# Reworking the packed path's adjacency check: how zeros are counted on ScalarE, and the columns and comparisons that form the fallback flag

A Trainium2 kernel in raw Bass, reviewed for correctness before it was run.

## The reference

~~~python
import numpy as np
import jax
import jax.numpy as jnp
def _softmax(x, axis=-1):
    return jax.nn.softmax(x, axis=axis)
def _gelu(x):
    return jax.nn.gelu(x, approximate=True)
def _silu(x):
    return jax.nn.silu(x)
def _sigmoid(x):
    return jax.nn.sigmoid(x)
def _layernorm(x, axis=-1, eps=1e-05):
    m = jnp.mean(x, axis=axis, keepdims=True)
    v = jnp.var(x, axis=axis, keepdims=True)
    return (x - m) / jnp.sqrt(v + eps)
def _scatter_add(tgt, idx, src, axis=0):
    return tgt.at[idx].add(src)
def _segment_sum(src, seg, n):
    return jax.ops.segment_sum(src, seg, n)
kernel_name = 'mk_adj_resnorm_d2_adj_r2_7188f0'
def setup_inputs(seed: int=0):
    np.random.seed(seed)
    _w = jnp.asarray
    def _rec_inputs():
        import jax
        import jax.numpy as jnp
        _gk = jax.random.key(seed)
        x = -0.0002037 + 1 * jax.random.normal(jax.random.fold_in(_gk, 1), (5000, 128), jnp.float32)
        _a = jax.random.bernoulli(jax.random.fold_in(_gk, 2), 0.0032, (5000, 5000))
        _a = jnp.logical_or(_a, jnp.swapaxes(_a, -1, -2))
        _a = jnp.logical_or(_a, jnp.eye(5000, dtype=bool))
        _af = _a.astype(jnp.float32)
        adj = _af
        return (x, adj)
    x, adj = _rec_inputs()
    def _L0_gnn_setup():
        import jax, jax.numpy as jnp
        import numpy as np
        N = 5000
        F = 128
        C = 16
        AL = 0.1
        EPS = 1e-12
        key = jax.random.key(seed)
        k1, k2, k3, k4 = jax.random.split(key, 4)
        A = (jax.random.uniform(k1, (N, N)) > 0.99).astype(jnp.float32)
        x = jax.random.normal(k2, (N, F), dtype=jnp.float32)
        h0 = jax.random.normal(k3, (N, F), dtype=jnp.float32)
        labels = jax.random.randint(k4, (N,), 0, C)
        y = jax.nn.one_hot(labels, C, dtype=jnp.float32)
        return {'input': x, 'A': A, 'h0': h0, 'y': y}
    _L0_gnn_all = _L0_gnn_setup()
    _L0_gnn_in = {k: v for k, v in _L0_gnn_all.items() if k in ('h0', 'y')}
    del _L0_gnn_all
    def _L1_gnn_setup():
        import jax, jax.numpy as jnp
        import numpy as np
        N = 3072
        HID = 128
        T = 350
        DENSITY = 0.05
        key = jax.random.key(seed)
        k1, k2, k3, k4, k5, k6 = jax.random.split(key, 6)
        h = jax.random.normal(k1, (N, HID), dtype=jnp.float32)
        a = jax.random.uniform(k2, (N, N), dtype=jnp.float32)
        mask = jax.random.uniform(k3, (N, N)) < DENSITY
        adj = jnp.where(mask, a, 0.0)
        simlar = jax.random.normal(k4, (N, N), dtype=jnp.float32)
        s = 1.0 / np.sqrt(HID)
        W_proj = jax.random.uniform(k5, (HID, HID), minval=-s, maxval=s, dtype=jnp.float32)
        b_proj = jnp.zeros((HID,), dtype=jnp.float32)
        W_gcn = jax.random.uniform(k6, (HID, HID), minval=-s, maxval=s, dtype=jnp.float32)
        b_gcn = jnp.zeros((HID,), dtype=jnp.float32)
        return {'h': h, 'adj': adj, 'simlar': simlar, 'W_proj': W_proj, 'b_proj': b_proj, 'W_gcn': W_gcn, 'b_gcn': b_gcn}
    _L1_gnn_all = _L1_gnn_setup()
    _L1_gnn_in = {k: v for k, v in _L1_gnn_all.items() if k in ('W_proj', 'b_proj', 'W_gcn', 'b_gcn')}
    del _L1_gnn_all
    return {'x': x, 'adj': adj, 'L0_gnn_h0': _L0_gnn_in['h0'], 'L0_gnn_y': _L0_gnn_in['y'], 'L1_gnn_W_proj': _L1_gnn_in['W_proj'], 'L1_gnn_b_proj': _L1_gnn_in['b_proj'], 'L1_gnn_W_gcn': _L1_gnn_in['W_gcn'], 'L1_gnn_b_gcn': _L1_gnn_in['b_gcn']}
def reference(x, adj, L0_gnn_h0, L0_gnn_y, L1_gnn_W_proj, L1_gnn_b_proj, L1_gnn_W_gcn, L1_gnn_b_gcn):
    import jax
    import jax.numpy as jnp
    def _L0_gnn_ref(input, A, h0, y):
        import jax, jax.numpy as jnp
        import numpy as np
        N = 5000
        F = 128
        C = 16
        AL = 0.1
        EPS = 1e-12
        adj = A * (y @ y.T)
        row_l1 = jnp.maximum(jnp.sum(jnp.abs(adj), axis=1, keepdims=True), EPS)
        adj = adj / row_l1
        support = adj @ input
        return (1.0 - AL) * support + AL * h0
    def _L1_gnn_ref(h, adj, simlar, W_proj, b_proj, W_gcn, b_gcn):
        import jax, jax.numpy as jnp
        import numpy as np
        N = 3072
        HID = 128
        T = 350
        DENSITY = 0.05
        sim = jnp.tanh(adj * simlar)
        filt = sim * (adj > 0).astype(sim.dtype)
        vals, idx = jax.lax.top_k(filt, T)
        nnz = jnp.sum(filt != 0, axis=1)
        keep = jnp.arange(T)[None, :] < nnz[:, None]
        rows = jnp.arange(filt.shape[0])[:, None]
        new_adj = jnp.zeros_like(filt).at[rows, idx].set(jnp.where(keep, vals, 0.0))
        h2 = jnp.tanh(h @ W_proj + b_proj)
        feat = jax.nn.relu(new_adj @ (h2 @ W_gcn) + b_gcn)
        return feat
    x = _layernorm(x + _L0_gnn_ref(x, adj, L0_gnn_h0, L0_gnn_y), axis=-1)
    x = _layernorm(x + _L1_gnn_ref(x, adj, adj, L1_gnn_W_proj, L1_gnn_b_proj, L1_gnn_W_gcn, L1_gnn_b_gcn), axis=-1)
    return x
_drawn_inputs = setup_inputs
def setup_inputs(seed=0):
    import zlib
    import numpy as np
    out = dict(_drawn_inputs(seed))
    spreads = {'L1_gnn_b_proj': (0.0, 0.1), 'L1_gnn_b_gcn': (0.0, 0.1)}
    factors = {}
    for name, (base, spread) in spreads.items():
        noise = np.random.default_rng([zlib.crc32(name.encode()), seed]).standard_normal(out[name].shape)
        drawn = base * np.exp(spread * noise) if base else spread * noise
        out[name] = jnp.asarray(drawn.astype(out[name].dtype))
    for name, factor in factors.items():
        out[name] = (out[name] * factor).astype(out[name].dtype)
    return out
~~~

## The kernel before

This version passed the check below.

Parts that the change does not touch are left out, as marked.

~~~python
from contextlib import ExitStack
import concourse.bass as bass
from concourse import mybir
P = 128
GROUP = 4
TOPK = 350
ALPHA = 0.1
L1_EPS = 1e-12
LN_EPS = 1e-5
TOP_BIT = 29
PER_BIT = 5
STEPS0 = 8
STEPS1 = 14 + PER_BIT * (TOP_BIT + 1)
ALU = mybir.AluOpType
ACT = mybir.ActivationFunctionType
F32 = mybir.dt.float32
BF16 = mybir.dt.bfloat16
I32 = mybir.dt.int32
F16 = mybir.dt.float16
U16 = mybir.dt.uint16
AX = mybir.AxisListType
BITS = 16
ONE_BIT = 14
LOW = 2048.0
HUGE = 3e38
PART_MAX = 32768.0
def packed_path(nc, x, adj, h0, y, w_proj, b_proj, w_gcn, b_gcn, out, flag):
    N, F = x.shape
    C = y.shape[1]
    FULL = N // P
    TAIL = N - FULL * P
    NB = FULL + 1
    LAST = NB - 1
    WORDS = P // BITS
    HB = (NB + 1) // 2
    HALF = [slice(0, HB * P), slice(HB * P, N)]
    PARTS = 2 * F + 1
    LAG = 4
    assert F == P and 0 < TAIL <= WORDS and C == BITS and FULL % 2 == 1 and FULL > LAG
    assert NB * WORDS <= 512
    def rows_of(b):
        return P if not isinstance(b, int) or b < FULL else TAIL
    def at(a, b, m):
        if isinstance(b, int):
            return a[0:m, b, :]
        return a[0:m, bass.ds(b, 1), :].rearrange("p a f -> p (a f)")
    def at_cols(a, b, m, lo, hi):
        if isinstance(b, int):
            return a[0:m, b, lo:hi]
        return a[0:m, bass.ds(b, 1), lo:hi].rearrange("p a f -> p (a f)")
    def row_range(b, m):
        return bass.ds(b * P, m)
    def steps(eng, step, lag):
        first = max(3, lag + 1 - lag % 2)
        for t in range(first):
            step(t, t % 2, t // 2)
        with eng.Fori((first - 1) // 2, (FULL - 1) // 2) as i:
            step(i * 2 + 1, 1, i)
            step(i * 2 + 2, 0, i + 1)
        for t in range(FULL, NB + lag):
            step(t, t % 2, t // 2)
    def valid(b):
        return not isinstance(b, int) or 0 <= b < NB
    with ExitStack() as ctx:
        def sb(name, shape, dt=F32):
            return ctx.enter_context(nc.sbuf_tensor(name, shape, dt))
        def ps(name, shape, dt=F32):
            return ctx.enter_context(nc.psum_tensor(name, shape, dt))
        def sem(name):
            return ctx.enter_context(nc.semaphore(name))
        ident = sb("ident", [P, P])
        ident_b = sb("ident_b", [P, P], BF16)
        pack = sb("pack", [P, WORDS], BF16)
        ones = sb("ones", [P, P])
        consts = sb("consts", [P, 6])
        neg_half, ln_eps, alpha, low_scale, tanh1, half_tanh1 = (consts[:, i:i + 1] for i in range(6))
        wp = sb("wp", [F, F])
        wg = sb("wg", [F, F])
        bp_col = sb("bp_col", [F, 1])
        bg_row = sb("bg_row", [1, F])
        bg_all = sb("bg_all", [P, F])
        y_nat = sb("y_nat", [P, NB, C])
        xs = sb("xs", [P, NB, F])
        x_parts = sb("x_parts", [P, NB, PARTS + 1], F16)
        f_parts = sb("f_parts", [P, NB, PARTS + 1], F16)
        a_words = sb("a_words", [P, NB, NB * WORDS], U16)
        g_words = sb("g_words", [P, NB, NB * WORDS], U16)
        setup = f_parts[:, :, :].rearrange("p b f -> p (b f)").bitcast(BF16)
        y2_t = setup[0:2 * C, 0:N]
        y2 = setup[:, N:N + NB * 2 * C].rearrange("p (b c) -> p b c", b=NB)
        y_halves = setup[:, N + NB * 2 * C:N + 2 * NB * 2 * C].rearrange("p (b c) -> p b c", b=NB)
        y_packed = sb("y_packed", [2 * C, NB * WORDS], BF16)
        a_rows = [[sb(f"a_rows{p}{h}", [P, HB * P]) for h in range(2)] for p in range(2)]
        a_bits = [sb(f"a_bits{h}", [P, HB * P], BF16) for h in range(2)]
        exp_out = sb("exp_out", [P, HB * P], BF16)
        turned = sb("turned", [P, 2, NB, P], U16)
        turned_f = turned[:, :, :, :].bitcast(F16)
        x_rest = turned[:, :, :, :].rearrange("p a b f -> p (a b f)").bitcast(F32)
        same_class = sb("same_class", [P, NB * WORDS], U16)
        h0_rows = [sb(f"h0_rows{p}", [P, F]) for p in range(2)]
        h0_part = sb("h0_part", [P, F])
        xh = [sb(f"xh{p}", [P, F]) for p in range(2)]
        low = [sb(f"low{p}", [P, F]) for p in range(2)]
        total = sb("total", [P, F])
        feat = sb("feat", [P, F])
        z = [sb(f"z{p}", [P, F]) for p in range(2)]
        stats = sb("stats", [P, 6])
        rs = sb("rs", [P, 2])
        mean_var = [sb(f"mean_var{p}", [P, 2]) for p in range(2)]
        var_eps = sb("var_eps", [P, 1])
        rstd = [sb(f"rstd{p}", [P, 1]) for p in range(2)]
        xn = [sb(f"xn{p}", [P, F]) for p in range(2)]
        xn_t = sb("xn_t", [F, P])
        h2_t = sb("h2_t", [F, P])
        f_rest = sb("f_rest", [P, F])
        zeros_in = sb("zeros_in", [P, 2 * NB])
        degree = sb("degree", [P, NB])
        good = sb("good", [P, 12])
        chk = sb("chk", [P, NB])
        chk_is = sb("chk_is", [P, NB])
        words = [ps(f"words{p}", [P, 512]) for p in range(2)]
        acc = [ps(f"acc{p}", [P, 512]) for p in range(2)]
        xnt_acc = ps("xnt_acc", [P, 512])
        proj_acc = ps("proj_acc", [P, 512])
        feat_acc = ps("feat_acc", [P, 512])
        y_turned = [a[0:2 * C, 0:2 * P].bitcast(BF16) for a in (proj_acc, feat_acc)]
        gram = [acc[0], acc[1], xnt_acc, proj_acc]
        s_const = sem("s_const")
        s_in = {n: sem(f"s_in_{n}") for n in ("y", "yt", "x", "xt", "wp", "wg", "bp", "bg")}
        s_cleared = sem("s_cleared")
        s_y = sem("s_y")
        s_yt = sem("s_yt")
        s_yt_sb = sem("s_yt_sb")
        s_yp = sem("s_yp")
        s_yp_sb = sem("s_yp_sb")
        s_gram = sem("s_gram")
        s_gram_act = sem("s_gram_act")
        s_gram_dve = sem("s_gram_dve")
        s_bias = sem("s_bias")
        s_bias_sb = sem("s_bias_sb")
        s_xhigh = sem("s_xhigh")
        s_xrest = sem("s_xrest")
        s_xlow = sem("s_xlow")
        s_rows = [[sem(f"s_rows{p}{h}") for h in range(2)] for p in range(2)]
        s_h0 = [sem(f"s_h0{p}") for p in range(2)]
        s_bits = sem("s_bits")
        s_counted = sem("s_counted")
        s_packed = sem("s_packed")
        s_words = sem("s_words")
        s_masked = sem("s_masked")
        s_unpacked = sem("s_unpacked")
        s_acc = sem("s_acc")
        s_low = sem("s_low")
        s_total = sem("s_total")
        s_h0part = sem("s_h0part")
        s_vareps = sem("s_vareps")
        s_floor = sem("s_floor")
        s_inverse = sem("s_inverse")
        s_z = sem("s_z")
        s_bn = sem("s_bn")
        s_biased = sem("s_biased")
        s_tanh1 = sem("s_tanh1")
        s_half = sem("s_half")
        s_all_good = sem("s_all_good")
        s_xh = sem("s_xh")
        s_stats = sem("s_stats")
        s_rstd = sem("s_rstd")
        s_xn = sem("s_xn")
        s_kept = sem("s_kept")
        s_xnt = sem("s_xnt")
        s_xnt_sb = sem("s_xnt_sb")
        s_proj = sem("s_proj")
        s_h2 = sem("s_h2")
        s_feat = sem("s_feat")
        s_high = sem("s_high")
        s_rest = sem("s_rest")
        s_flow = sem("s_flow")
        s_passed = sem("s_passed")
        s_degree = sem("s_degree")
# ... lines 180 to 194 left out
        def _(sp):
            def load_rows(t, par, pair):
# ... lines 197 to 199 left out
                for h in range(2):
                    if not isinstance(t, int) or t >= 2:
                        sp.wait_ge(s_bits, t * 2 - 3 + h)
                        sp.wait_ge(s_counted, t * 2 - 3 + h)
                    sp.dma_start(a_rows[par][h][0:m, 0:HALF[h].stop - HALF[h].start],
                                 adj[row_range(t, m), HALF[h]]).then_inc(s_rows[par][h], 16)
            def load_h0(t, par, pair):
# ... lines 207 to 236 left out
        def _(pool):
            pool.memset(ident[:, :], 0.0).then_inc(s_const, 1)
            pool.memset(ident_b[:, :], 0.0).then_inc(s_const, 1)
            pool.memset(pack[:, :], 0.0).then_inc(s_const, 1)
            pool.memset(ones[:, :], 1.0).then_inc(s_const, 1)
            for c, v in ((neg_half, -0.5), (ln_eps, LN_EPS), (alpha, ALPHA), (low_scale, LOW)):
                pool.memset(c, v).then_inc(s_const, 1)
# ... lines 244 to 247 left out
            for bit in range(BITS):
                pool.affine_select(out=pack[:, :], in_=pack[:, :], compare_op=ALU.not_equal,
                                   fill=float(1 << bit), base=-bit * WORDS, pattern=[[-1, WORDS]],
                                   channel_multiplier=1).then_inc(s_const, 1)
                pool.wait_ge(s_const, 11 + bit)
# ... lines 253 to 295 left out
        def _(pe):
# ... lines 297 to 308 left out
            for b in range(NB):
                mm = pe.matmul(xnt_acc[0:2 * C, b * WORDS:(b + 1) * WORDS], y_halves[:, b, :],
                               pack[:, :], start=True, stop=True)
            mm.then_inc(s_yp, 1)
            pe.wait_ge(s_in["bg"], 16)
            pe.wait_ge(s_yt_sb, -(-NB // 4))
            pe.matmul(feat_acc[:, 0:F], ones[0:1, :], bg_row[:, :], start=True, stop=True)\
                .then_inc(s_bias, 1)
            pe.wait_ge(s_yp_sb, 1)
            for b in range(NB):
                if b >= 4:
                    pe.wait_ge(s_gram_dve if b % 2 else s_gram_act, b // 2 - 1)
                k = rows_of(b)
                pe.matmul(gram[b % 4][0:k, 0:NB * WORDS], y2_t[:, b * P:b * P + k], y_packed[:, :],
                          start=True, stop=True)\
                    .then_inc(s_gram, 1)
            def pack_rows(t, par, m):
                for h in range(2):
                    pe.wait_ge(s_bits, t * 2 + h + 1)
                    if h == 0 and (not isinstance(t, int) or t >= 2):
                        pe.wait_ge(s_words, t - 1)
                    for b in range(h * HB, HB if h == 0 else NB):
                        k = rows_of(b)
                        c = b * P - HALF[h].start
                        mm = pe.matmul(words[par][0:k, b * WORDS:(b + 1) * WORDS],
                                       a_bits[h][0:m, c:c + k], pack[0:m, :], start=True, stop=True)
                    mm.then_inc(s_packed, 1)
            def multiply(n, par, m, parts):
                pe.wait_ge(s_unpacked, n + 1)
                if not isinstance(n, int) or n >= 2:
                    pe.wait_ge(s_total, n - 1)
                for b in range(NB):
                    k = rows_of(b)
                    mm = pe.matmul(acc[par][0:m, 0:PARTS], turned_f[0:k, par, b, 0:m],
                                   parts[0:k, b, 0:PARTS], start=(b == 0), stop=(b == LAST))
                mm.then_inc(s_acc, 1)
            def step(t, par, pair):
                odd = (par + 1) % 2
                if valid(t - 3):
                    m = rows_of(t - 3)
                    pe.wait_ge(s_xn, t - 2)
                    pe.transpose(xnt_acc[:, 0:m], xn[odd][0:m, :], ident[0:m, 0:m]).then_inc(s_xnt, 1)
                if valid(t):
                    pack_rows(t, par, rows_of(t))
                if valid(t - 3):
                    pe.wait_ge(s_xnt_sb, t - 2)
                    pe.matmul(proj_acc[:, 0:m], wp[:, :], xn_t[:, 0:m], start=True, stop=True)\
                        .then_inc(s_proj, 1)
                if valid(t - 4):
                    m = rows_of(t - 4)
                    pe.wait_ge(s_h2, t - 3)
                    if not isinstance(t, int) or t >= 5:
                        pe.wait_ge(s_rest, t - 4)
                    pe.matmul(feat_acc[0:m, 0:F], h2_t[:, 0:m], wg[:, :], start=True, stop=True)\
                        .then_inc(s_feat, 1)
                if valid(t - 1):
                    multiply(t - 1, odd, rows_of(t - 1), x_parts)
            pe.wait_ge(s_gram_act, NB // 2)
            pe.wait_ge(s_gram_dve, NB // 2)
            pe.wait_ge(s_bias_sb, 1)
            pe.wait_ge(s_cleared, 3)
            pe.wait_ge(s_xlow, 1)
            for n in ("wp", "wg"):
                pe.wait_ge(s_in[n], 16)
            steps(pe, step, LAG)
            pe.wait_ge(s_flow, NB)
            steps(pe, lambda t, par, pair: multiply(t + NB, par, rows_of(t), f_parts), 0)
            pe.wait_ge(s_all_good, 1)
            pe.matmul(feat_acc[0:1, 0:1], good[:, 11:12], ones[:, 0:1], start=True, stop=True)\
                .then_inc(s_sum, 1)
        @block.scalar
        def _(act):
            act.wait_ge(s_const, 8)
            act.activation(tanh1, ones[:, 0:1], ACT.Tanh).then_inc(s_tanh1, 1)
            act.wait_ge(s_cleared, 2)
            for b in range(0, NB, 2):
                copy_gram(lambda o, i: act.activation(o, i, ACT.Copy), act, b)
            act.wait_ge(s_in["x"], 16)
            act.wait_ge(s_in["xt"], 16)
            act.activation(x_parts[:, :, 0:F], xs[:, :, :], ACT.Copy).then_inc(s_xhigh, 1)
            def count_zeros(t, par, pair, h, m):
                act.wait_ge(s_rows[par][h], pair * 16 + 16)
                w = HALF[h].stop - HALF[h].start
                col = zeros_in[0:m, bass.ds(t * 2 + h, 1)]
                act.wait_ge(s_counted, t * 2 + h)
                act.activation(exp_out[0:m, 0:w], a_rows[par][h][0:m, 0:w], ACT.Exp, scale=-HUGE,
                               accum_out=col).then_inc(s_counted, 1)
            def copy_low(n, par, m):
                if not isinstance(n, int) or n >= 2:
                    act.wait_ge(s_total, n - 1)
                act.wait_ge(s_acc, n + 1)
                act.activation(low[par][0:m, :], acc[par][0:m, F:2 * F], ACT.Copy, scale=1.0 / LOW)\
                    .then_inc(s_low, 1)
            def step(t, par, pair):
                odd = (par + 1) % 2
                if valid(t - 3):
                    m3 = rows_of(t - 3)
                    act.wait_ge(s_xnt, t - 2)
                    act.activation(xn_t[:, 0:m3], xnt_acc[:, 0:m3], ACT.Copy).then_inc(s_xnt_sb, 1)
                if valid(t):
                    count_zeros(t, par, pair, 0, rows_of(t))
                if valid(t - 4):
                    m4 = rows_of(t - 4)
                    act.wait_ge(s_feat, t - 3)
                    act.activation(at_cols(f_parts, t - 4, m4, 0, F), feat_acc[0:m4, 0:F], ACT.Copy)\
                        .then_inc(s_high, 1)
                if valid(t - 2):
                    copy_low(t - 2, par, rows_of(t - 2))
                if valid(t - 3):
                    act.wait_ge(s_proj, t - 2)
                    act.activation(h2_t[:, 0:m3], proj_acc[:, 0:m3], ACT.Tanh, bias=bp_col[:, :])\
                        .then_inc(s_h2, 1)
                if valid(t):
                    count_zeros(t, par, pair, 1, rows_of(t))
                    act.wait_ge(s_packed, t * 2 + 2)
                    act.activation(at(a_words, t, P), words[par][:, 0:NB * WORDS], ACT.Copy)\
                        .then_inc(s_words, 1)
            act.wait_ge(s_in["bp"], 16)
            steps(act, step, LAG)
            def step1(t, par, pair):
                m = rows_of(t)
                act.wait_ge(s_acc, t + (NB + 1))
                act.sem_inc(s_passed, 1)
                act.activation(degree[0:m, bass.ds(t, 1)], acc[par][0:m, 2 * F:2 * F + 1], ACT.Copy,
                               scale=0.5).then_inc(s_degree, 1)
                copy_low(t + NB, par, m)
            steps(act, step1, 0)
        @block.vector
        def _(dve):
            dve.memset(y_nat[:, FULL, :], 0.0)
            dve.memset(xs[:, FULL, :], 0.0).then_inc(s_cleared, 1)
            for p in range(2):
                dve.memset(words[p][:, LAST * WORDS:NB * WORDS], 0.0)
            dve.memset(g_words[:, :, LAST * WORDS:NB * WORDS], 0)
            dve.memset(zeros_in[:, :], N / 2)
            dve.memset(degree[:, :], 0.0)
            dve.memset(x_parts[:, :, 2 * F], 1.0)
            dve.memset(y_halves, 0.0).then_inc(s_cleared, 1)
            dve.wait_ge(s_in["y"], 16)
            dve.wait_ge(s_in["yt"], 16)
            dve.wait_ge(s_cleared, 2)
            dve.tensor_copy(y2[:, :, 0:C], y_nat[:, :, :])
            dve.tensor_copy(y2[:, :, C:2 * C], y_nat[:, :, :]).then_inc(s_y, 1)
            dve.tensor_copy(y_halves[0:P // 2, :, 0:C], y_nat[0:P // 2, :, :])
            dve.tensor_copy(y_halves[P // 2:P, :, C:2 * C], y_nat[P // 2:P, :, :]).then_inc(s_y, 1)
            for g in range(-(-NB // 4)):
                dve.wait_ge(s_yt, g + 1)
                w = min((g + 1) * 4 * P, N) - g * 4 * P
                dve.tensor_copy(y2_t[:, g * 4 * P:g * 4 * P + w],
                                y_turned[g % 2][:, 0:w]).then_inc(s_yt_sb, 1)
            dve.wait_ge(s_yp, 1)
            dve.tensor_copy(y_packed[:, :], xnt_acc[0:2 * C, 0:NB * WORDS]).then_inc(s_yp_sb, 1)
            dve.wait_ge(s_bias, 1)
            dve.tensor_copy(bg_all[:, :], feat_acc[:, 0:F]).then_inc(s_bias_sb, 1)
            for b in range(1, NB, 2):
                copy_gram(dve.tensor_copy, dve, b)
# ... lines 465 to 467 left out
            dve.wait_ge(s_xrest, 1)
            dve.tensor_scalar(x_parts[:, :, F:2 * F], x_rest, LOW, None, ALU.mult).then_inc(s_xlow, 1)
            dve.wait_ge(s_xlow, 1)
            dve.wait_ge(s_gram_dve, NB // 2)
# ... lines 472 to 501 left out
            def step(t, par, pair):
# ... lines 503 to 509 left out
                if valid(t):
                    m = rows_of(t)
                    for h in range(2):
                        w = HALF[h].stop - HALF[h].start
                        dve.wait_ge(s_rows[par][h], pair * 16 + 16)
                        if not isinstance(t, int) or t >= 1:
                            dve.wait_ge(s_packed, t * 2 - 1 + h)
                        dve.tensor_scalar(a_bits[h][0:m, 0:w], a_rows[par][h][0:m, 0:w], 1.0, None,
                                          ALU.is_equal).then_inc(s_bits, 1)
                if valid(t - 4):
                    m = rows_of(t - 4)
                    dve.wait_ge(s_high, t - 3)
                    if late:
                        dve.wait_ge(s_flow, t - 4)
                    dve.tensor_tensor(f_rest[0:m, :], feat_acc[0:m, 0:F], at_cols(f_parts, t - 4, m, 0, F),
                                      ALU.subtract).then_inc(s_rest, 1)
                if valid(t - 1):
# ... lines 527 to 539 left out
                    dve.reciprocal(rs[0:m, 1:2], rs[0:m, 0:1]).then_inc(s_inverse, 1)
                    add_low(t - 2, par, m)
                    dve.wait_ge(s_inverse, t - 1)
                    dve.wait_ge(s_xh, t - 1)
                    if not isinstance(t, int) or t >= 4:
                        dve.wait_ge(s_xn, t - 3)
                    dve.scalar_tensor_tensor(z[par][0:m, :], total[0:m, :], rs[0:m, 1:2],
                                             xh[par][0:m, :], ALU.mult, ALU.add).then_inc(s_z, 1)
                    moments(t - 2, par, m)
            steps(dve, step, LAG)
            dve.wait_ge(s_tanh1, 1)
            dve.tensor_scalar(half_tanh1, tanh1, 0.5, None, ALU.mult).then_inc(s_half, 1)
            dve.wait_ge(s_half, 1)
            dve.wait_ge(s_kept, NB)
            dve.wait_ge(s_xnt, NB)
            def step1(t, par, pair):
                odd = (par + 1) % 2
                if valid(t):
                    unpack(t + NB, par, rows_of(t), at(a_words, t, P))
                if valid(t - 2):
                    if not isinstance(t, int) or t >= 4:
                        dve.wait_ge(s_out[par], (pair - 1) * 16)
                    normalize(t + (NB - 2), par, rows_of(t - 2)).then_inc(s_result, 1)
                if valid(t - 1):
                    m = rows_of(t - 1)
                    add_low(t + (NB - 1), odd, m)
                    dve.scalar_tensor_tensor(feat[0:m, :], total[0:m, :], half_tanh1[0:m, :],
                                             bg_all[0:m, :], ALU.mult, ALU.add).then_inc(s_biased, 1)
                    dve.wait_ge(s_biased, t)
                    if not isinstance(t, int) or t >= 3:
                        dve.wait_ge(s_result, t - 2)
                    dve.scalar_tensor_tensor(z[odd][0:m, :], feat[0:m, :], 0.0, at(xs, t - 1, m),
                                             ALU.max, ALU.add).then_inc(s_z, 1)
                    moments(t + (NB - 1), odd, m)
            steps(dve, step1, 2)
            k = [0]
            def done(ins):
                k[0] += 1
                ins.then_inc(s_good, 1)
                dve.wait_ge(s_good, k[0])
            dve.wait_ge(s_degree, NB)
            done(dve.memset(chk[:, 0:6], 0.0))
            for i, op in ((0, ALU.max), (3, ALU.min)):
                done(dve.tensor_reduce(chk[:, i:i + 1], x_parts[:, :, 0:F], AX.XY, op))
                done(dve.tensor_reduce(chk[:, i + 1:i + 2], f_parts[:, 0:FULL, 0:F], AX.XY, op))
                done(dve.tensor_reduce(chk[0:TAIL, i + 2:i + 3], f_parts[0:TAIL, FULL, 0:F], AX.X, op))
            done(dve.tensor_scalar(good[:, 0:3], chk[:, 0:3], PART_MAX, None, ALU.is_le))
            done(dve.tensor_scalar(good[:, 3:6], chk[:, 3:6], -PART_MAX, None, ALU.is_ge))
            done(dve.tensor_reduce(chk[:, :], y_nat[:, :, :], AX.X, ALU.add))
            done(dve.tensor_scalar(chk[:, :], chk[:, :], 1.0, None, ALU.is_le))
            done(dve.tensor_reduce(good[:, 6:7], chk[:, :], AX.X, ALU.min))
            done(dve.scalar_tensor_tensor(y_nat[:, :, :].rearrange("p b c -> p (b c)"),
                                          y_nat[:, :, :].rearrange("p b c -> p (b c)"), 1.0,
                                          y_nat[:, :, :].rearrange("p b c -> p (b c)"),
                                          ALU.is_equal, ALU.is_equal, accum_out=chk[:, 0:1]))
            done(dve.tensor_scalar(good[:, 7:8], chk[:, 0:1], float(NB * C), None, ALU.is_equal))
            zeros_in_2 = zeros_in[:, :].rearrange("p (b h) -> p b h", h=2)
            done(dve.tensor_tensor(chk[:, :], zeros_in_2[:, :, 0], zeros_in_2[:, :, 1], ALU.add))
            done(dve.tensor_tensor(chk[:, :], chk[:, :], degree[:, :], ALU.add))
            for i, (bound, op) in enumerate(((N - 0.25, ALU.is_gt), (N + 0.25, ALU.is_lt))):
                done(dve.tensor_scalar(chk_is[:, :], chk[:, :], bound, None, op))
                done(dve.tensor_reduce(good[:, 8 + i:9 + i], chk_is[:, :], AX.X, ALU.min))
            done(dve.tensor_scalar(chk[:, :], degree[:, :], float(TOPK), None, ALU.is_le))
            done(dve.tensor_reduce(good[:, 10:11], chk[:, :], AX.X, ALU.min))
            done(dve.tensor_reduce(good[:, 11:12], good[:, 0:11], AX.X, ALU.min))
            dve.sem_inc(s_all_good, 1)
            dve.wait_ge(s_sum, 1)
            dve.tensor_scalar(flag[:, :], feat_acc[0:1, 0:1], float(P), None, ALU.not_equal)\
                .then_inc(s_flag, 1)
def general_path(nc, x, adj, h0, y, w_proj, b_proj, w_gcn, b_gcn, out, flag):
    N, F = x.shape
    C = y.shape[1]
    FULL = N // P
    TAIL = N - FULL * P
    NB = FULL + 1
    NG = -(-NB // GROUP)
    assert F == P and 0 < TAIL <= 32
    def rows_of(b):
        return P if b < FULL else TAIL
    def blocks_of(g):
        return range(g * GROUP, min((g + 1) * GROUP, NB))
    def cols_of(g):
        return slice(g * GROUP * P, min((g + 1) * GROUP * P, N))
    with ExitStack() as ctx:
        def sb(name, shape, dt=F32):
            return ctx.enter_context(nc.sbuf_tensor(f"general_{name}", shape, dt))
        def ps(name, shape, dt=F32):
            return ctx.enter_context(nc.psum_tensor(f"general_{name}", shape, dt))
        def sem(name):
            return ctx.enter_context(nc.semaphore(f"general_{name}"))
        ident = sb("ident", [P, P])
        ones = sb("ones", [1, P])
        neg_half = sb("neg_half", [P, 1])
        wp = sb("wp", [F, F])
        wg = sb("wg", [F, F])
        bp_col = sb("bp_col", [F, 1])
        bg_row = sb("bg_row", [1, F])
        bg_all = sb("bg_all", [P, F])
        y_nat = sb("y_nat", [P, NB, C])
        y_t = sb("y_t", [C, N])
        xs = sb("xs", [P, NB, F])
        h0s = sb("h0s", [P, NB, F])
        x1 = sb("x1", [P, NB, F])
        feats = sb("feats", [P, NB, F])
        a_rows = sb("a_rows", [P, N])
        weights = sb("weights", [P, N])
        scratch = sb("scratch", [P, N])
        weights_t = sb("weights_t", [P, NB, P])
        y_block = sb("y_block", [C, P])
        col = sb("col", [P, 16])
        icol = sb("icol", [P, 8], I32)
        stats = sb("stats", [P, 8])
        z = sb("z", [P, F])
        z1 = sb("z1", [P, F])
        xn = sb("xn", [P, F])
        xn_t = sb("xn_t", [F, P])
        h2_t = sb("h2_t", [F, P])
        result = sb("result", [P, F])
        gram = [ps(f"gram{i}", [P, GROUP * P]) for i in range(2)]
        turned = [ps(f"turned{i}", [P, GROUP, P]) for i in range(2)]
        support = ps("support", [P, F])
        small = ps("small", [P, GROUP, P])
        s_const = sem("s_const")
        s_in = [sem(f"s_in{i}") for i in range(9)]
# ... lines 664 to 696 left out
        def _(sp):
            bad = sp.value_load(flag[0:1, 0:1], min_val=0, max_val=1)
            with sp.If(bad != 0):
# ... lines 700 to 709 left out
                def load(t, s, m):
                    sp.wait_ge(s_rows_free, s)
                    sp.dma_start(a_rows[0:m, :], adj[row_range(t, m), :]).then_inc(s_rows, 16)
                def store(t, m):
                    sp.wait_ge(s_result, t + 1)
# ... lines 715 to 725 left out
        def _(pool):
            bad = pool.value_load(flag[0:1, 0:1], min_val=0, max_val=1)
            with pool.If(bad != 0):
                pool.memset(ident[:, :], 0.0).then_inc(s_const, 1)
                pool.memset(ones[:, :], 1.0).then_inc(s_const, 1)
                pool.memset(neg_half[:, :], -0.5).then_inc(s_const, 1)
                pool.wait_ge(s_const, 3)
# ... lines 733 to 743 left out
        def _(pe):
            bad = pe.value_load(flag[0:1, 0:1], min_val=0, max_val=1)
            with pe.If(bad != 0):
# ... lines 747 to 757 left out
                pe.wait_ge(s_setup_dve, NG)
                pe.matmul(small[:, 0, :], ones[:, :], bg_row[:, :], start=True, stop=True)\
                    .then_inc(s_setup_pe, 1)
                pe.wait_ge(s_setup_dve, NG + 1)
                for i in (2, 3, 6, 7):
                    pe.wait_ge(s_in[i], 16)
                def gram_rows(t, m):
                    pe.wait_ge(s_yblock, t + 1)
                    for g in range(NG):
                        c = cols_of(g)
                        pe.wait_ge(s_gram_free, t * NG + (g + 1))
                        pe.matmul(gram[g % 2][0:m, 0:c.stop - c.start], y_block[:, 0:m], y_t[:, c],
                                  start=True, stop=True).then_inc(s_gram, 1)
                def product(s, m, rhs):
                    pe.wait_ge(s_scaled, s + 1)
# ... lines 773 to 785 left out
                def layer0(t, m):
# ... lines 787 to 790 left out
                    pe.wait_ge(s_xnt_sb, t + 1)
                    pe.matmul(small[:, 1, 0:m], wp[:, :], xn_t[:, 0:m], start=True, stop=True)\
                        .then_inc(s_proj, 1)
                    pe.wait_ge(s_h2, t + 1)
                    pe.matmul(small[0:m, 2, :], h2_t[:, 0:m], wg[:, :], start=True, stop=True)\
                        .then_inc(s_feat, 1)
                with pe.Fori(0, FULL) as t:
# ... lines 798 to 804 left out
        def _(act):
            bad = act.value_load(flag[0:1, 0:1], min_val=0, max_val=1)
            with act.If(bad != 0):
# ... lines 808 to 819 left out
                def layer0(t, m):
                    act.wait_ge(s_weighted, t + 1)
                    act.activation(a_rows[0:m, :], weights[0:m, :], ACT.Abs, accum_out=col[0:m, 0:1])\
                        .then_inc(s_rowsum, 1)
                    copy_turned(t, m)
                    act.wait_ge(s_xnt, t + 1)
                    act.activation(xn_t[:, 0:m], small[:, 0, 0:m], ACT.Copy).then_inc(s_xnt_sb, 1)
                    act.wait_ge(s_proj, t + 1)
                    act.activation(h2_t[:, 0:m], small[:, 1, 0:m], ACT.Tanh, bias=bp_col[:, :])\
                        .then_inc(s_h2, 1)
                def layer1(t, m):
                    act.wait_ge(s_rows, t * 16 + 16 * (NB + 1))
                    act.wait_ge(s_support, t + NB)
                    act.activation(weights[0:m, :], a_rows[0:m, :], ACT.Square).then_inc(s_tanh, 1)
                    act.wait_ge(s_tanh, t * 2 + 1)
                    act.activation(weights[0:m, :], weights[0:m, :], ACT.Tanh).then_inc(s_tanh, 1)
# ... lines 836 to 844 left out
        def _(dve):
            bad = dve.value_load(flag[0:1, 0:1], min_val=0, max_val=1)
            with dve.If(bad != 0):
# ... lines 848 to 868 left out
                def layer_norm(s, m, zin, zout):
                    done(dve.bn_stats(stats[0:m, 0:6], zin[0:m, :]))
                    dve.sem_inc(s_passed, 1)
                    done(dve.bn_aggr(col[0:m, 2:4], stats[0:m, 0:6]))
                    dve.tensor_scalar(col[0:m, 4:5], col[0:m, 3:4], LN_EPS, None, ALU.add)\
                        .then_inc(s_var, 1)
                    dve.wait_ge(s_rstd, s + 1)
# ... lines 876 to 881 left out
                def layer0(t, m):
# ... lines 883 to 885 left out
                    for g in range(NG):
                        c = cols_of(g)
                        dve.wait_ge(s_gram, t * NG + (g + 1))
                        dve.tensor_tensor(weights[0:m, c], gram[g % 2][0:m, 0:c.stop - c.start],
                                          a_rows[0:m, c], ALU.mult).then_inc(s_gram_free, 1)
                    dve.wait_ge(s_gram_free, t * NG + (NG + 2))
                    dve.sem_inc(s_weighted, 1)
                    dve.wait_ge(s_rowsum, t + 1)
                    done(dve.tensor_scalar(col[0:m, 1:2], col[0:m, 0:1], L1_EPS, None, ALU.max))
                    done(dve.reciprocal(col[0:m, 1:2], col[0:m, 1:2]))
                    done(dve.tensor_scalar(weights[0:m, :], weights[0:m, :], col[0:m, 1:2], None, ALU.mult))
                    dve.sem_inc(s_scaled, 1)
                    dve.sem_inc(s_rows_free, 1)
# ... lines 899 to 909 left out
                def layer1(t, m):
# ... lines 911 to 913 left out
                    dve.wait_ge(s_tanh, t * 2 + 2)
                    done(dve.scalar_tensor_tensor(weights[0:m, :], a_rows[0:m, :], 0.0, weights[0:m, :],
                                                  ALU.is_gt, ALU.mult))
                    done(dve.memset(thr, 0.0))
                    done(dve.memset(bit, 1 << TOP_BIT))
                    dve.sem_inc(s_passed, 1)
                    start = base[0] + base[1]
                    with dve.Fori(0, TOP_BIT + 1) as i:
                        base[:] = [start + i * PER_BIT, 0]
                        done(dve.tensor_tensor(cand, thr.bitcast(I32), bit, ALU.bitwise_or))
                        done(dve.tensor_scalar(scratch[0:m, :], weights[0:m, :], cand.bitcast(F32), None,
                                               ALU.is_ge, ALU.add, accum_out=n_ge))
                        done(dve.tensor_scalar(mask, n_ge, float(TOPK), None, ALU.is_ge))
                        dve.sem_inc(s_passed, 1)
                        done(dve.copy_predicated(thr.bitcast(I32), mask, cand))
                        done(dve.tensor_scalar(bit, bit, 1, None, ALU.logical_shift_right))
                        assert base[1] == PER_BIT
                    base[:] = [start + PER_BIT * (TOP_BIT + 1), 0]
                    done(dve.tensor_scalar(scratch[0:m, :], weights[0:m, :], thr, None,
                                           ALU.is_gt, ALU.add, accum_out=n_gt))
                    done(dve.tensor_scalar(need, n_gt, -1.0, float(TOPK), ALU.mult, ALU.add))
                    done(dve.tensor_scalar(scratch[0:m, :], weights[0:m, :], thr, None, ALU.is_equal))
                    done(dve.tensor_tensor_scan(a_rows[0:m, :], scratch[0:m, :], scratch[0:m, :], 0.0,
                                                ALU.add, ALU.max))
                    done(dve.scalar_tensor_tensor(scratch[0:m, :], a_rows[0:m, :], need, scratch[0:m, :],
                                                  ALU.is_le, ALU.mult))
                    dve.sem_inc(s_rows_free, 1)
                    done(dve.scalar_tensor_tensor(scratch[0:m, :], weights[0:m, :], thr, scratch[0:m, :],
                                                  ALU.is_gt, ALU.add))
                    done(dve.tensor_tensor(weights[0:m, :], weights[0:m, :], scratch[0:m, :], ALU.mult))
                    dve.sem_inc(s_scaled, 1)
# ... lines 945 to 949 left out
                    layer_norm(t + NB, m, z, result).then_inc(s_result, 1)
                    assert start is not None and base[1] == STEPS1 - 3 - PER_BIT * (TOP_BIT + 1)
                with dve.Fori(0, FULL) as t:
                    layer0(t, P)
# ... lines 954 to 957 left out
def gnn_kernel(nc, x, adj, h0, y, w_proj, b_proj, w_gcn, b_gcn, out):
    with nc.sbuf_tensor("flag", [1, 1], I32) as flag:
        packed_path(nc, x, adj, h0, y, w_proj, b_proj, w_gcn, b_gcn, out, flag)
        general_path(nc, x, adj, h0, y, w_proj, b_proj, w_gcn, b_gcn, out, flag)
_INS = ['x', 'adj', 'L0_gnn_h0', 'L0_gnn_y', 'L1_gnn_W_proj', 'L1_gnn_b_proj', 'L1_gnn_W_gcn', 'L1_gnn_b_gcn']
def kernel(**inputs):
# ... lines 964 to 969 left out
    for name in _INS:
        a = _np.ascontiguousarray(inputs[name])
        arrays[f"in_{name}_dram"] = a
        args.append(nc.dram_tensor(f"in_{name}_dram", a.shape, _mybir.dt.from_np(a.dtype), kind="ExternalInput").ap())
    shape = inputs['x'].shape
    args.append(nc.dram_tensor("out_0_dram", shape, _mybir.dt.from_np(_np.dtype('float32')), kind="ExternalOutput").ap())
# ... lines 976 to 979 left out
~~~

## The change

The packed path is valid only if every adjacency entry is exactly 0 or 1, so it counts the zeros of each row, adds the degree and compares the total with N. The change counts zeros with `Relu(1 - 2^63 * a)` in place of `Exp(-3e38 * a)`. A zero then contributes exactly 1 and a one contributes exactly 0, so the two-sided window around N becomes a single equality. This removes the `chk_is` scratch tensor, one column of `good` and two VectorE instructions from the tail of the path.

~~~diff
--- before.py
+++ after.py
@@ -21,9 +21,9 @@
 AX = mybir.AxisListType
 BITS = 16
 ONE_BIT = 14
 LOW = 2048.0
-HUGE = 3e38
+HUGE = 2.0 ** 63
 PART_MAX = 32768.0
 def packed_path(nc, x, adj, h0, y, w_proj, b_proj, w_gcn, b_gcn, out, flag):
     N, F = x.shape
     C = y.shape[1]
@@ -91,9 +91,9 @@
         y_halves = setup[:, N + NB * 2 * C:N + 2 * NB * 2 * C].rearrange("p (b c) -> p b c", b=NB)
         y_packed = sb("y_packed", [2 * C, NB * WORDS], BF16)
         a_rows = [[sb(f"a_rows{p}{h}", [P, HB * P]) for h in range(2)] for p in range(2)]
         a_bits = [sb(f"a_bits{h}", [P, HB * P], BF16) for h in range(2)]
-        exp_out = sb("exp_out", [P, HB * P], BF16)
+        count_out = sb("count_out", [P, HB * P], BF16)
         turned = sb("turned", [P, 2, NB, P], U16)
         turned_f = turned[:, :, :, :].bitcast(F16)
         x_rest = turned[:, :, :, :].rearrange("p a b f -> p (a b f)").bitcast(F32)
         same_class = sb("same_class", [P, NB * WORDS], U16)
@@ -114,11 +114,10 @@
         h2_t = sb("h2_t", [F, P])
         f_rest = sb("f_rest", [P, F])
         zeros_in = sb("zeros_in", [P, 2 * NB])
         degree = sb("degree", [P, NB])
-        good = sb("good", [P, 12])
+        good = sb("good", [P, 11])
         chk = sb("chk", [P, NB])
-        chk_is = sb("chk_is", [P, NB])
         words = [ps(f"words{p}", [P, 512]) for p in range(2)]
         acc = [ps(f"acc{p}", [P, 512]) for p in range(2)]
         xnt_acc = ps("xnt_acc", [P, 512])
         proj_acc = ps("proj_acc", [P, 512])
@@ -373,9 +372,9 @@
             steps(pe, step, LAG)
             pe.wait_ge(s_flow, NB)
             steps(pe, lambda t, par, pair: multiply(t + NB, par, rows_of(t), f_parts), 0)
             pe.wait_ge(s_all_good, 1)
-            pe.matmul(feat_acc[0:1, 0:1], good[:, 11:12], ones[:, 0:1], start=True, stop=True)\
+            pe.matmul(feat_acc[0:1, 0:1], good[:, 10:11], ones[:, 0:1], start=True, stop=True)\
                 .then_inc(s_sum, 1)
         @block.scalar
         def _(act):
             act.wait_ge(s_const, 8)
@@ -390,9 +389,10 @@
                 act.wait_ge(s_rows[par][h], pair * 16 + 16)
                 w = HALF[h].stop - HALF[h].start
                 col = zeros_in[0:m, bass.ds(t * 2 + h, 1)]
                 act.wait_ge(s_counted, t * 2 + h)
-                act.activation(exp_out[0:m, 0:w], a_rows[par][h][0:m, 0:w], ACT.Exp, scale=-HUGE,
+                act.activation(count_out[0:m, 0:w], a_rows[par][h][0:m, 0:w], ACT.Relu,
+                               bias=ones[0:m, 0:1], scale=-HUGE,
                                accum_out=col).then_inc(s_counted, 1)
             def copy_low(n, par, m):
                 if not isinstance(n, int) or n >= 2:
                     act.wait_ge(s_total, n - 1)
@@ -595,14 +595,13 @@
             done(dve.tensor_scalar(good[:, 7:8], chk[:, 0:1], float(NB * C), None, ALU.is_equal))
             zeros_in_2 = zeros_in[:, :].rearrange("p (b h) -> p b h", h=2)
             done(dve.tensor_tensor(chk[:, :], zeros_in_2[:, :, 0], zeros_in_2[:, :, 1], ALU.add))
             done(dve.tensor_tensor(chk[:, :], chk[:, :], degree[:, :], ALU.add))
-            for i, (bound, op) in enumerate(((N - 0.25, ALU.is_gt), (N + 0.25, ALU.is_lt))):
-                done(dve.tensor_scalar(chk_is[:, :], chk[:, :], bound, None, op))
-                done(dve.tensor_reduce(good[:, 8 + i:9 + i], chk_is[:, :], AX.X, ALU.min))
+            done(dve.tensor_scalar(chk[:, :], chk[:, :], float(N), None, ALU.is_equal))
+            done(dve.tensor_reduce(good[:, 8:9], chk[:, :], AX.X, ALU.min))
             done(dve.tensor_scalar(chk[:, :], degree[:, :], float(TOPK), None, ALU.is_le))
-            done(dve.tensor_reduce(good[:, 10:11], chk[:, :], AX.X, ALU.min))
-            done(dve.tensor_reduce(good[:, 11:12], good[:, 0:11], AX.X, ALU.min))
+            done(dve.tensor_reduce(good[:, 9:10], chk[:, :], AX.X, ALU.min))
+            done(dve.tensor_reduce(good[:, 10:11], good[:, 0:10], AX.X, ALU.min))
             dve.sem_inc(s_all_good, 1)
             dve.wait_ge(s_sum, 1)
             dve.tensor_scalar(flag[:, :], feat_acc[0:1, 0:1], float(P), None, ALU.not_equal)\
                 .then_inc(s_flag, 1)
~~~

## The check

The check is the build for the chip, then a run in the instruction-level simulator with its race detector on. The run must end, and the outputs must be finite and agree with the reference within bounds. The ways it can end:

A. it passes
B. a data race: two accesses to the same memory (SBUF, PSUM or DRAM) that nothing orders, a PSUM bank conflict among them
C. a semaphore race: a wait that different increments can meet, or an increment or clear that is not ordered with a wait and can change what the wait sees
D. deadlock or hang: instructions wait on each other for ever, whether the build finds the cycle, the simulator stops, or the run times out
E. NaN or inf turns up in an output or on the way
F. wrong values: finite, but they differ from the reference by more than the check allows
G. a read of memory that was never written or still holds another tile's data, or an access out of bounds
H. the build refuses the kernel: no space, an operand or instruction that the hardware rules do not allow, or a check of the builder such as low-precision accumulation
I. the chip stops the program with an error

## The review, before the run

**Numerics of the new count (highest risk).** ScalarE applies `scale` and `bias` before the function. For a = 0 the argument is 0 + 1, so Relu gives 1. For a = 1 it is 1 - 2^63, which fp32 rounds to -2^63, and Relu gives 0. Nothing overflows on this input.

The bf16 `count_out` holds 0 and 1 exactly. N = 5000 gives FULL = 39, TAIL = 8, NB = 40 and HB = 20. The halves are 2560 and 2440 wide, so each accumulated sum is an integer of at most 2560 and exact in fp32.

**Exact equality.** The test is now `float(N), None, ALU.is_equal`, with no slack, so `degree` must be an exact integer.
- `ONE_BIT = 14` is the fp16 pattern 0x4000, which is 2.0.
- The product with the ones column sums 2.0 × 1.0 in fp32, and `scale=0.5` restores an integer.
- The write of 1.0 to `f_parts` column 2F is in elided code. The old window of ±0.25 relied on the same column.

The rows of block 39 beyond the tail are never counted. `dve.memset(zeros_in[:, :], N / 2)` leaves 2500 twice there and `degree` is cleared to 0, so the total is 5000 and the equality holds.

**Fallback.** If the equality failed, `flag` would be 1 and the general path would recompute the output. A miscount would therefore not directly produce wrong values.

**Tiny or negative entries.** Positive values below about 2^-88 now count as zero. Even 5000 of them divided by `L1_EPS` are negligible in layer 0. A negative entry can in principle cancel a missing count, but the drawn adjacency holds only 0 and 1.

**The new operand `ones[0:m, 0:1]`.** Pool writes `ones` once, as the fourth `s_const` increment. ScalarE starts with `act.wait_ge(s_const, 8)` and already read `ones[:, 0:1]` for `tanh1`. No later writer is shown. It is fp32, [m, 1], with the same start partition and row count as the input, including m = 8. A [P, 1] bias is already used with Tanh through `bp_col`.

**Function choice.** The Trainium skill's page "ScalarE: Activation LUTs" lists relu as filler in every table set, so Relu adds no missing-table hazard. Accumulator output and dtypes are as they were for Exp.

**Buffers around the count.** `count_out` takes the place of `exp_out` with the same shape. It is rewritten only by ScalarE, after `act.wait_ge(s_counted, t * 2 + h)`. `a_rows` is still released by `s_counted` and `s_bits`, with one increment per half, so the loader's waits `t * 2 - 3 + h` are unaffected. The ordering of `zeros_in` into the final checks is unchanged.

**Columns of `good`.** Columns 0–2 and 3–5 hold the range checks, 6 the class sum and 7 the check that every entry of `y` is 0 or 1. Column 8 is now the count and 9 the degree bound. Column 10 is the minimum over `good[:, 0:10]`. PE reads `good[:, 10:11]`, inside the new width of 11, and the reduction does not read its own output. All eleven columns are written on 128 partitions. The column sum is 128 when all pass, which matches `float(P)`.

**`chk` overwritten in place.** The equality writes over `chk`. The minimum then reads the new values and the step after it rebuilds `chk` from `degree`, so nothing needs the old sums. Each step is inside `done`, which waits for its own increment before the next instruction.

**Semaphore counts.** Two `done` calls disappear. The wait uses `k[0]`, so it follows automatically. `s_all_good` is still raised once after the last `done`, and `s_sum` and `s_flag` are untouched.

**Space and names.** The SBUF footprint shrinks by 164 bytes of payload per partition. `chk` stays 4-byte aligned after a 44-byte `good`. No visible use of `exp_out` or `chk_is` remains.

**Least trusted place.** The exact comparison with N deserves the least trust, because it turns any inexactness in count or degree into a switch to the slow path. For 0/1 input every term is an exact integer.

Chances: A 94%, B 1%, C 0.5%, D 1%, E 0.5%, F 1%, G 0.5%, H 1%, I 0.5%.

Forecast: A

## The result

The version passed the check.

## Which parts matter

Each of these was run through the same check:

- the change without its part at lines 25 to 25 (from `HUGE = 3e38`) of the kernel before: passed the check
- the change without its part at lines 377 to 377 (from `pe.matmul(feat_acc[0:1, 0:1], good[:, 11:12], ones[:, 0:1], start=True`) of the kernel before: was refused by the build ("IndexError: slice (Some(11), Some(12), None) for dimension 1 is out of range [0, 11] for [128, 11] /   line 975, in kernel: gnn_kernel(nc, *args) /   line 959, in gnn_kernel: packed_path(nc, x, adj, h0, y, w_proj, b_proj, w_gcn, b_gcn, out, flag)")

## Why

The old and new counts must give the same answer on a 0/1 adjacency, and the new one must be exact because the test is now `float(N), None, ALU.is_equal`.

**The count.** ScalarE computes `func(scale * in + bias)`. With `bias=ones[0:m, 0:1]` and `scale=-HUGE`, an entry of 0 gives Relu(1) = 1. An entry of 1 gives Relu(1 - 2^63) = 0. The halves are 2560 and 2440 wide, so each `accum_out` sum is an integer of at most 2560, exact in fp32.

The run that kept `HUGE = 3e38` also passed. There an entry of 1 gives about -3e38, which is still finite, and Relu still gives 0. The smaller constant is therefore not what makes the change pass on this input. It gives finite headroom: with 3e38 an entry a little above 1.13 would already overflow the argument. Such entries were not run.

**The slip to avoid here.** Dropping the bias while keeping Relu would make a zero contribute 0. The total would then be only the degree, the equality would fail, and `flag` would send the work to the general path. Not run.

**The total.** `degree` is an fp32 sum of 2.0 × 1.0 products scaled by 0.5, so it is an integer. Rows of the last block beyond the 8 real ones keep 2500 + 2500 from `dve.memset(zeros_in[:, :], N / 2)` and a degree of 0, so they also total 5000.

**The columns of `good`.** The tensor shrinks from 12 to 11 columns, and three places must move together: the reductions that fill columns 8 and 9, the final minimum, and PE's read.
- The final step reads `good[:, 0:10]` and writes `good[:, 10:11]`, so it does not read its own output. Leaving the range at `0:11` would read column 10 before anything wrote it. Not run.
- PE reads `good[:, 10:11]`. With that part left out, PE still asked for `good[:, 11:12]` and the build stopped: "slice (Some(11), Some(12), None) for dimension 1 is out of range [0, 11]". Here the old index fell outside the smaller tensor, so the build caught the omission.

**Ordering.** `ones` is written by the Pool instruction that carries the fourth `s_const` increment, and ScalarE starts with `act.wait_ge(s_const, 8)`. `count_out` belongs to ScalarE alone, whose next count waits for `act.wait_ge(s_counted, t * 2 + h)`. The increments of `s_counted` are still one per half, so the row loader's waits see the same values as before.

On VectorE every check step runs inside `done`, which waits for its own increment. The target is `k[0]`, so removing two calls renumbers the rest. This is what makes the in-place overwrite of `chk` by the equality safe before the minimum reads it. PE's final matmul waits for `s_all_good`.

**What the evidence does not settle.** A pass does not show that `flag` was 0. A failed equality would hand the output to the general path, which is meant to give the same answer. That the equality holds is an argument from the code. The guard was also not run on an adjacency that should be rejected. It is weaker there in at least one way: an entry of -2^-63 contributes 2 and can offset an entry of 0.5, which contributes 0 to both counts.

## On a chip

The exact equality needs Relu to return exactly 1 at 1 and 0 at -2^63 on the chip; the Trainium skill's page "ScalarE: Activation LUTs" gives relu a generation budget of one unit in the last place and places relu in every table set, but shows no measurement of this use. If the count were off on the chip, the code would raise `flag` and take the general path, so the first sign would be lost speed.

## The review in hindsight

The forecast of A was right. Two steps decided it: working out Relu's argument for entries 0 and 1 together with the exact integer sums, and walking `good` column by column up to "PE reads `good[:, 10:11]`, inside the new width of 11". The build's refusal of the version with the old PE index confirms that this column was a coupling to check.

One estimate is too narrow. "Positive values below about 2^-88 now count as zero" looks at a single element. An accumulator between 2048 and 2560 has a step of 2^-12, and the later VectorE sum near 5000 has a step of 2^-11, so a shortfall of 2^-13 or a little more can vanish in the sums, and entries of 2^-76 or a little more can pass as zeros. Divided by `L1_EPS` these are still negligible, so the conclusion stands.

Of the scale, the review examined only the new value. The run with `HUGE = 3e38` shows that the constant made no difference to the check on this input.

## What to carry to other kernels

When a tolerance is replaced by an exact comparison, show that every term and every partial sum is an exact integer in the accumulator's format, including rows that are only initialised. When a scratch tensor loses a column, follow every index into it on every engine: here an old index on PE was refused by the build, but only because it fell outside the new width. Where a check selects a fallback path, remember that a pass does not say which path produced the output.
